# A change to a kernel

A Trainium2 kernel in raw Bass. Each change is traced through the code before it is run; then its result is given, and at the end why.

## The inputs

The reference program's inputs, by name, type and shape:

~~~text
x: float32 [128, 768]
src: int32 [2176]
dst: int32 [2176]
edge_attr_256: float32 [2176, 256]
L0_gnn_Wn: float32 [768, 768]
L0_gnn_bn: float32 [768]
L0_gnn_We: float32 [768, 256]
L0_gnn_be: float32 [768]
L0_gnn_W1: float32 [3, 768, 1536]
L0_gnn_b1: float32 [3, 768]
L0_gnn_ln_g: float32 [3, 768]
L0_gnn_ln_b: float32 [3, 768]
L0_gnn_W2: float32 [3, 768, 768]
L0_gnn_b2: float32 [3, 768]
L0_gnn_Wqkv: float32 [2304, 768]
L0_gnn_bqkv: float32 [2304]
L0_gnn_Wo: float32 [768, 768]
L0_gnn_bo: float32 [768]
L1_gnn_W: float32 [64, 64]
L1_gnn_attn_l: float32 [1, 12, 64]
L1_gnn_attn_r: float32 [1, 12, 64]
L1_gnn_W_res: float32 [64, 64]
L2_gnn_W1: float32 [768, 768]
L2_gnn_att_src1: float32 [768]
L2_gnn_att_dst1: float32 [768]
L2_gnn_b1: float32 [768]
L2_gnn_W2: float32 [768, 768]
L2_gnn_att_src2: float32 [768]
L2_gnn_att_dst2: float32 [768]
L2_gnn_b2: float32 [768]
L3_gnn_W1: float32 [768, 1024]
L3_gnn_a_src1: float32 [4, 256]
L3_gnn_a_dst1: float32 [4, 256]
L3_gnn_b1: float32 [1024]
L3_gnn_g1: float32 [1024]
L3_gnn_be1: float32 [1024]
L3_gnn_Wr1: float32 [768, 1024]
L3_gnn_br1: float32 [1024]
L3_gnn_W2: float32 [1024, 768]
L3_gnn_a_src2: float32 [1, 768]
L3_gnn_a_dst2: float32 [1, 768]
L3_gnn_b2: float32 [768]
L3_gnn_g2: float32 [768]
L3_gnn_be2: float32 [768]
L3_gnn_Wr2: float32 [1024, 768]
L3_gnn_br2: float32 [768]
~~~

## The kernel

This version passes the check below. Parts that the changes do not touch are left out, as marked.

~~~python
import concourse.bass as bass
from concourse import mybir
from contextlib import ExitStack
F32 = mybir.dt.float32
BF16 = mybir.dt.bfloat16
F32R = mybir.dt.float32r
I32 = mybir.dt.int32
ALU = mybir.AluOpType
ACT = mybir.ActivationFunctionType
AX = mybir.AxisListType
P = 128
D = 768
DE = 256
E = 2176
EC = E // P
KC = D // P
HALF = D // 2
HC = 3
LAYERS = 3
H0, DH = 8, 96
# ... lines 21 to 30 left out
U_WN, U_WE, U_LAYER, U_Q, U_K, U_V, U_WO, U_C1, U_C2 = 0, 3, 9, 36, 39, 42, 45, 48, 51
U_G1, U_R1, U_G2, U_R2, U_END = 54, 58, 62, 66, 70
# ... lines 33 to 39 left out
def layer_low(l, j):
    if j == REGION - 1:
        return "pool_low", 2 * l + 1
    if j == 1 and l > 0:
        return "pool_low", 2 * l
# ... lines 45 to 51 stand in the diff
    if u in POOL_LOWS:
        return "pool_late_low", POOL_LOWS.index(u) + 1
    return "late_low", [v for v in LATE if v not in POOL_LOWS].index(u) + 1
def high_place(u):
    if U_V <= u < U_V + 3:
        return (u - U_V) * UNIT
    if U_WO <= u < U_WO + 3:
        return (3 + u - U_WO) * UNIT
    if U_G1 <= u < U_R1:
        return (REGION + u - U_G1) * UNIT
    if U_G2 <= u < U_R2:
        return (u - U_G2) * UNIT
# ... lines 64 to 68 left out
ROWS = [
    [("bn", D)] + [("b1", LAYERS * D), ("b2", LAYERS * D)] + [("bo", D), ("c2b", D)],
    [("bqkv", 3 * D), ("g1b", D3), ("g2b", D), ("r2b", D), ("ln2b", D)],
# ... lines 72 to 85 left out
ATT_AT = {"c1": (0, 2 * D), "c2": (2 * D, 2 * D), "g1": (4 * D, 2 * D3), "g2": (4 * D + 2 * D3, 2 * D)}
CONV = {"c1": 0, "c2": 1, "g1": 2, "g2": 4}
CONV_H = {"c1": 0, "c2": 2, "g1": 4, "g2": 6}
W_START, W_WEIGHTS, W_EDGES, W_COUNTS, W_NORM, W_PROB, W_BLOCK, W_COPY, W_B1 = 6, 3, 3, 2, 10, 4, 12, 2, 6
DST = 32
TERMS = {"c1": 1, "c2": 2}
GAIN2_AT = 6 * D + 2 * D3
def gnn_kernel(nc, x_in, src_in, dst_in, edge_in, stream_in, cols_in, rows_in, blk_in, blka_in, att_in, out):
    ctx = ExitStack()
    with ctx:
# ... lines 96 to 98 left out
        def sem(name):
            if name not in sems:
                sems[name] = ctx.enter_context(nc.semaphore(name))
            return sems[name]
# ... lines 103 to 121 left out
        ident = sb("ident", [P, P])
        identb = sb("identb", [P, P], BF16)
# ... lines 124 to 128 left out
        cnt, edge_sum = graph_sum[:, 0:P], graph_sum[:, P:P + DE]
# ... lines 130 to 132 left out
        mask1 = sb("mask1", [P, 4, P], BF16)
# ... lines 134 to 138 left out
        actT = sb("actT", [P, KC, P])
        hidT, (bias_high,) = sb_under("hidT", [P, K3, P], [("bias_high", [P, D3], F32R)])
        norm, (first_high,) = sb_under("norm", [P, D3], [("first_high", [P, K3, P], F32R)])
        h_nat, (bias_low, ones_r) = sb_under("h_nat", [P, D3], [("bias_low", [P, D], F32R), ("ones_r", [P, D3 - D], F32R)])
        edge_sumT = hidT[:, KC:K3, :]
# ... lines 144 to 157 left out
        RG = 2 * H1 * P + 4 * D + 4 * H0 * P - D
        with nc.sbuf_tensor("edge_parts", [P, EC * (2 * P + DE)], F32R) as edge_parts:
            pass
        region, (_, act_parts) = sb_under("region", [P, RG], [
            ("region_head", [P, RG - 6 * D], F32), ("act_parts", [P, 6 * D], F32R)])
        deep_high, deep_low = (act_parts[:, i * D3:(i + 1) * D3].rearrange("p (k n) -> p k n", k=K3) for i in (1, 2))
        assert 3 * D3 <= 4 * D
        agg_high, agg_low, hid_high, hid_low, act_high, act_low = (
            act_parts[:, i * D:(i + 1) * D].rearrange("p (k n) -> p k n", k=KC) for i in range(6))
        act_highs = [act_high if l else first_high for l in range(LAYERS)]
        def part(at, n):
            return region[:, at:at + n]
# ... lines 170 to 176 left out
        rows_f, rows_r = part(TAIL, sum(ROW_COLS)), part(TAIL + sum(ROW_COLS), sum(ROW_COLS))
        colf = part(TAIL + 2 * sum(ROW_COLS), P)
        assert TAIL + 2 * sum(ROW_COLS) + P <= RG
        junk = [nodes[:, 0:HALF], nodes[:, HALF:D]]
        w_l = part(0, H1 * P).rearrange("p (h n) -> p h n", h=H1)
# ... lines 182 to 189 stand in the diff
        V0 = 12 * P
        att = {"c1": att_c1[:, :], "c2": pair[:, :, :].rearrange("p a n -> p (a n)")[:, 0:2 * D],
               "g1": part(V0, 2 * D3), "g2": part(V0 + 2 * D3, 2 * D)}
        gain2 = part(V0 + 2 * D3 + 2 * D, D)
        assert V0 + 2 * D3 + 3 * D <= RG - 6 * D + D3
        watt = {n: sb("watt_" + n, [P, KC, DST + 1]) for n in ("c1", "c2")}
# ... lines 196 to 198 left out
        bank = [ctx.enter_context(nc.psum_tensor(f"bank{i}", [P, 512], F32)) for i in range(8)]
        A, T, G = bank[0:4], bank[4:6], bank[6:8]
        NB = [G[0], G[1], A[0], A[1]]
        head_sum = [G[0], G[1], T[0]]
        QUAD = 4 * O1
        hidden_banks = [A[0:2] if l % 2 == 0 else G for l in range(LAYERS)]
        spare_banks = [G if l % 2 == 0 else A[0:2] for l in range(LAYERS)]
# ... lines 206 to 210 left out
        def _(sp):
# ... lines 212 to 262 left out
            for l in range(LAYERS - 1):
# ... lines 264 to 266 left out
                if l == 0:
                    load_vectors("c1")
# ... lines 269 to 272 left out
            for u in range(U_Q, U_V):
                layer_read(LAYERS - 1, u % REGION)
                load(unit_index(u), place(u), u % REGION)
            load_vectors("c2")
            sp.wait_ge(sem("hidden_proj"), 2 * LAYERS)
            for u in range(U_C1, U_C2):
                sp.wait_ge(sem(f"weights{u % REGION}_in"), 16 * (U_Q // REGION + (1 if u % REGION < PRELUDE else 0)))
                load(unit_index(u), place(u), u % REGION)
            for u in range(U_V, U_V + 3):
# ... lines 282 to 284 left out
            for u in range(U_C2, U_C2 + 3):
                follow(u)
            sp.wait_ge(sem("q_proj"), 2)
            for u in range(U_WO, U_WO + 3):
                follow(u)
            sp.wait_ge(sem("v_proj"), 2)
            for u in (*range(U_G1, U_G1 + 3), *range(U_G1 + 6, U_G1 + REGION)):
                follow(u)
            sp.wait_ge(sem("out_proj"), 2)
            for u in range(U_G1 + 3, U_G1 + 6):
# ... lines 295 to 307 left out
            for u in range(U_G1 + REGION, U_R2 + 1):
# ... lines 309 to 315 left out
        def _(pool):
# ... lines 317 to 324 left out
            for n in ("c1", "c2"):
# ... lines 326 to 332 left out
            def reciprocal_deviation(n):
                pool.wait_ge(sem("ln_var"), n + 1)
                pool.tensor_tensor(rstd[:, :], mv[:, 1:2], mhalf[:, :], ALU.pow).then_inc(sem("ln_rstd"), 1)
            def subtract_high(l, j):
                u = slice(j * UNIT, (j + 1) * UNIT)
                pool.wait_ge(sem("weight_high"), REGION * l + (j + 1))
                pool.tensor_tensor(lows_r[:, u], ring[:, u], highs_r[:, u].bitcast(F32), ALU.subtract
                                   ).then_inc(sem("pool_low"), 1)
            for l in range(LAYERS):
                reciprocal_deviation(l)
# ... lines 343 to 355 stand in the diff
        def _(pe):
            def keep_warm(bank_, n):
                for _ in range(n):
                    pe.matmul(bank_[:, :], warm[:, 0:P], warm[:, :], start=True, stop=True)
            def arrived(u, j):
                pe.wait_ge(sem(f"weights{j}_in"), 16 * (u // REGION + (1 if j < PRELUDE else 0)))
            def add_row(dst, name, at, n, start=False, stop=True, open_group=False):
                g, off = ROW_AT[name]
                b = ROW_BASE[g]
                return pe.matmul(dst[:, 0:n], ones3[b:b + 3, :], row3[b:b + 3, bass.ds(at + off, n)],
                                 start=start, stop=stop, skip_group_check=open_group)
            def first_rows(banks, name, at, w, stop=False):
                for half in range(2):
                    add_row(banks[half], name, at + half * w, w, start=True, stop=stop)
            def products(u0, bank_, lhsT, chunks, half, w, ks, ready=None, stop=False):
                for k in ks:
                    b = (half * chunks + k) * w
                    u = u0 + b // UNIT
                    if b % UNIT == 0 or k == ks[0]:
                        arrived(u, u % REGION)
                    if ready is not None:
                        ready(k)
# ... lines 378 to 381 left out
            def project(u0, banks, lhsT, chunks, done, row=None, at=0, more=None, w=HALF, ready=None):
                for half in range(2):
                    mm = products(u0, banks[half], lhsT, chunks, half, w, range(chunks),
                                  ready if half == 0 else None, stop=row is None)
                    if row is not None:
                        mm = add_row(banks[half], row, at + half * w, w)
                    mm.then_inc(sem(done), 1)
                    if more is not None:
                        more(half)
# ... lines 391 to 393 left out
            def late_products(u0, bank_, parts_, chunks, half, w, passes=("high", "low"), ready=None, ks=None,
                              stop=False, after_rows=False):
                high, low = parts_
                ks = range(chunks) if ks is None else ks
                for which in passes:
                    for k in ks:
                        b = (half * chunks + k) * w
                        u = u0 + b // UNIT
                        wh, wl = late_rounded(u, b % UNIT, w), place(u) + b % UNIT
                        if ready is not None:
                            ready(which, k)
                        if which == "high":
                            if (b % UNIT == 0 or k == ks[0]) and u in LATE:
                                pe.wait_ge(sem(low_signal(u)[0]), low_signal(u)[1])
                            elif b % UNIT == 0 or k == ks[0]:
                                layer_unit(LAYERS, u % REGION)
                            pe.matmul(bank_[:, 0:w], high[:, k, :], wh,
                                      start=(k == 0 and not after_rows), stop=False)
                            mm = pe.matmul(bank_[:, 0:w], high[:, k, :], rounded(wl, w), start=False, stop=False)
                        else:
                            mm = pe.matmul(bank_[:, 0:w], low[:, k, :], wh, start=False,
                                           stop=(stop and k == chunks - 1))
                return mm
            def late_project(u0, banks, parts_, done, row=None, at=0, ready=None, more=None):
                for half in range(2):
                    mm = late_products(u0, banks[half], parts_, KC, half, HALF, ready=ready if half == 0 else None,
                                       stop=row is None, after_rows=row is None)
                    if row is not None:
                        mm = add_row(banks[half], row, at + half * HALF, HALF)
                    mm.then_inc(sem(done), 1)
                    if more is not None:
                        more(half)
# ... lines 426 to 431 left out
            def halves_of_actT(n):
                def ready(k):
                    if k % HC == 0:
                        pe.wait_ge(sem("actT"), n + k // HC)
                return ready
            def transposes(src, banks, done, per=HC, n=KC):
                for c in range(n):
                    mm = pe.transpose(banks[c // per][:, (c % per) * P:(c % per + 1) * P],
# ... lines 440 to 468 left out
            pe.wait_ge(sem("ident"), 1)
# ... lines 470 to 494 left out
            pe.transpose(G[1][:, 0:P], cnt, ident[:, :]).then_inc(sem("graph_T"), 1)
            pe.transpose(G[0][:, 0:P], edge_sum[:, 0:P], ident[:, :])
            pe.transpose(G[0][:, P:2 * P], edge_sum[:, P:2 * P], ident[:, :]).then_inc(sem("graph_T"), 1)
# ... lines 498 to 516 left out
            def high_products(l, bank_, b0, xs, opens=False):
                for k, (high, _, ready, _) in enumerate(xs):
                    b = b0 + k * HALF
                    ready()
                    if b % UNIT == 0 or k == 0:
                        layer_unit(l, b // UNIT)
                    pe.matmul(bank_[:, 0:HALF], high, highs_r[:, b:b + HALF],
                              start=opens and k == 0, stop=True, skip_group_check=True)
                    mm = pe.matmul(bank_[:, 0:HALF], high, lows_r[:, b:b + HALF],
                                   start=False, stop=True, skip_group_check=True)
                return mm
            def low_products(bank_, b0, xs, ks):
                for k in ks:
                    _, low, _, ready = xs[k]
                    b = b0 + k * HALF
                    ready()
                    mm = pe.matmul(bank_[:, 0:HALF], low, highs_r[:, b:b + HALF],
                                   start=False, stop=True, skip_group_check=True)
                return mm
            def after(*waits):
                def ready():
                    for name, value in waits:
                        pe.wait_ge(sem(name), value)
                return ready
            def layer(l):
                xs = [(act_highs[l][:, k, :], act_low[:, k, :],
                       after(*([("act_high", 2 * l + (1 + k // HC))] if k % HC == 0 else [])),
                       after(*([("act_low", 2 * l + (1 + k // HC))] if k % HC == 0 else []))) for k in range(KC)]
# ... lines 545 to 547 left out
                for half in range(2):
                    b0 = half * 2 * KC * HALF
                    high_products(l, hidden_banks[l][half], b0, xs, opens=l == 0).then_inc(sem("hidden_read"), 1)
                    if l == 0:
                        pe.wait_ge(sem("rows_ready"), 48)
                        add_row(hidden_banks[l][half], "b1", half * HALF, HALF, open_group=True)
                    low_products(hidden_banks[l][half], b0, xs, range(2 * KC)).then_inc(sem("hidden_proj"), 1)
                first_rows(A[2:4], "b2", l * D, HALF, stop=True)
                if l + 1 < LAYERS:
                    first_rows(spare_banks[l], "b1", (l + 1) * D, HALF, stop=True)
                keep_warm(T[0], W_NORM - (5 if l + 1 < LAYERS else 3))
                for c in range(KC):
# ... lines 560 to 563 left out
                    if c < 2 and l + 1 < LAYERS:
                        mm = pe.matmul(chunk_bank[l][c], norm[:, c * P:(c + 1) * P], ident[:, :],
                                       start=False, stop=True, skip_group_check=True)
                    else:
                        mm = pe.transpose(chunk_bank[l][c], norm[:, c * P:(c + 1) * P], ident[:, :])
# ... lines 569 to 581 left out
            for half in range(2):
                if half == 1:
                    first_rows(A[0:2], "bqkv", 0, HALF)
                pe.wait_ge(sem("nodes"), 2 * LAYERS + half + 1)
                for c in range(HC):
                    cc = half * HC + c
                    mm = pe.transpose(T[half][:, c * P:(c + 1) * P], nodes[:, cc * P:(cc + 1) * P], ident[:, :])
                mm.then_inc(sem("actT_psum"), 1)
# ... lines 590 to 609 stand in the diff
                for h in range(4 * b, 4 * b + 4):
# ... lines 611 to 628 stand in the diff
                mm.then_inc(sem("attn_psum"), 1)
            for half in range(2):
                pe.wait_ge(sem("attended"), half + 1)
                for c in range(HC):
                    cc = half * HC + c
                    mm = pe.transpose(G[half][:, c * P:(c + 1) * P], norm[:, cc * P:(cc + 1) * P], ident[:, :])
                mm.then_inc(sem("attnT_psum"), 1)
            late_project(U_WO, A[2:4], (hid_high, hid_low), "out_proj", ready=
                         lambda which, k: pe.wait_ge(sem("attnT_" + which), k // HC + 1) if k % HC == 0 else None)
            def x_transposes(n):
                banks, filled = (G, A[2]) if n == 2 else (T, A[0] if n == 1 else G[0])
                if n == 2:
                    first_rows(T, "g1b", 0, 512, stop=True)
                keep_warm(filled, W_BLOCK + (2, 5, 0)[n])
                for half in range(2):
                    pe.wait_ge(sem("x_ready"), 2 * n + half + 1)
                    for c in range(HC):
                        cc = half * HC + c
                        mm = pe.transpose(banks[half][:, c * P:(c + 1) * P], x[:, cc * P:(cc + 1) * P], ident[:, :])
                    mm.then_inc(sem("actT_psum"), 1)
                keep_warm(filled, W_COPY)
            x_transposes(0)
            pe.wait_ge(sem("actT"), 6)
# ... lines 652 to 654 left out
            EB = [G[0], G[1], T[0]]
            for b in range(3):
                pe.matmul(EB[b][:, :], identb[:, :], mask1[:, :, :].rearrange("p h n -> p (h n)"),
                          start=True, stop=True)
                for h in range(4 * b, 4 * b + 4):
                    o = EB[b][:, (h % 4) * P:(h % 4 + 1) * P]
                    pe.matmul(o, w_l[:, h, :], actT[:, h // 2, :], start=False, stop=True, skip_group_check=True)
                    mm = pe.matmul(o, actT[:, h // 2, :], w_r[:, h, :], start=False, stop=True,
                                   skip_group_check=True)
                mm.then_inc(sem("b1_logits"), 1)
            for c in range(KC):
                mm = pe.matmul(A[c // HC][:, (c % HC) * P:(c % HC + 1) * P], actT[:, c, :], bd[:, 0:P],
# ... lines 667 to 669 left out
            for c in range(KC):
                pe.matmul(A[2 + c // 4][:, (c % 4) * P:(c % 4 + 1) * P], actT[:, c, :], bd[:, P:2 * P],
                          start=True, stop=True)
            AB = [A[0], A[1], T[1]]
            def head_transposes_back(b):
                pe.wait_ge(sem("ft"), min(b, 1) + 1)
                pe.wait_ge(sem("b1_weighted"), 4 * b + 4)
                for h in range(4 * b, 4 * b + 4):
                    mm = pe.transpose(AB[b][:, (h % 4) * P:(h % 4 + 1) * P], e12[:, h, :], ident[:, :])
                mm.then_inc(sem("b1_alphaT_psum"), 1)
            def aggregate_heads(b):
                pe.wait_ge(*((sem("b1_alphaT"), b) if b else (sem("b1_first_alphaT"), 1)))
                for h in range(4 * b, 4 * b + 4):
                    mm = pe.matmul(head_sum[b][:, (h % 4) * O1:(h % 4 + 1) * O1], alphaT12[:, h, :],
                                   h_nat[:, h * O1:(h + 1) * O1], start=True, stop=True)
# ... lines 685 to 687 left out
            keep_warm(T[1], 1)
            aggregate_heads(0)
            keep_warm(T[1], 1)
# ... lines 691 to 693 left out
            def terms(lhsT, name, ready=None):
                pe.wait_ge(sem(name + "_watt"), 1)
                for k in range(KC):
                    if ready is not None:
                        ready(k)
                    mm = pe.matmul(G[1][0:DST + 1, 0:P], watt[name][:, k, :], lhsT[:, k, :],
                                   start=(k == 0), stop=(k == KC - 1))
                mm.then_inc(sem("conv_terms"), 1)
            def logits(eb, heads, name):
                pe.wait_ge(sem("masks"), 2)
                pe.matmul(eb[:, 0:heads * P], identb[:, :], mask2[:, 0:heads, :].rearrange("p h n -> p (h n)"),
# ... lines 705 to 717 left out
            def convolve(u0, banks, lhsT, name):
                products(u0, banks[0], lhsT, KC, 0, HALF, range(KC), stop=True).then_inc(sem(name + "_proj"), 1)
# ... lines 720 to 722 left out
                products(u0, banks[1], lhsT, KC, 1, HALF, [KC - 1], stop=True).then_inc(sem(name + "_proj"), 1)
                pe.wait_ge(sem("conv_alphaT"), CONV[name] + 1)
            x_transposes(1)
            pe.wait_ge(sem("actT"), 8)
            terms(actT, "c1")
            convolve(U_C1, A[0:2], actT, "c1")
            for c in range(KC):
                if c % HC == 0:
                    pe.wait_ge(sem("conv_h"), CONV_H["c1"] + c // HC + 1)
# ... lines 732 to 737 left out
            for half in range(2):
                pe.wait_ge(sem("conv_h"), CONV_H["c2"] + half + 1)
                pe.matmul(A[half][:, 0:HALF], alphaT4[:, 0, :], h_nat[:, half * HALF:(half + 1) * HALF],
                          start=True, stop=False)
                add_row(A[half], "c2b", half * HALF, HALF).then_inc(sem("c2_agg"), 1)
# ... lines 743 to 773 left out
            late_products(U_G1, A[0], (act_high, act_low), KC, 0, 512, stop=True, ready=lambda which, k: pe.wait_ge(
# ... lines 775 to 777 left out
            late_products(U_G1, A[1], (act_high, act_low), KC, 1, 512, ["low"], stop=True).then_inc(sem("g1_proj"), 1)
            pe.wait_ge(sem("actT"), 10)
# ... lines 780 to 829 left out
            second_residual(1, ["low"]).then_inc(sem("r2_proj"), 1)
        @block.scalar
        def _(act):
            def copy_actT(n, banks=T):
                for half in range(2):
                    act.wait_ge(sem("actT_psum"), n + half + 1)
                    act.copy(actT[:, half * HC:(half + 1) * HC, :].rearrange("p k n -> p (k n)"),
                             banks[half][:, 0:HALF]).then_inc(sem("actT"), 1)
            def high_part(l, j):
                act.wait_ge(sem(f"weights{j}_in"), 16 * l + (32 if j < PRELUDE else 16))
                u = slice(j * UNIT, (j + 1) * UNIT)
                act.copy(highs_r[:, u], ring[:, u]).then_inc(sem("weight_high"), 1)
# ... lines 842 to 848 left out
            act.copy(ones_r[:, 0:P], onesf[:, :]).then_inc(sem("ones_r"), 1)
            copy_actT(0)
            act.wait_ge(sem("node_bias_in"), 32)
            act.copy(bias_high[0:1, 0:D], node_bias).then_inc(sem("bias_high"), 1)
            def feature_high(i):
                k = slice(EDGE_CUTS[i], EDGE_CUTS[i + 1])
                act.wait_ge(sem(f"edges{i}_in"), 16)
                act.copy(src_edge[:, k, P:P + DE], features[:, k, :]).then_inc(sem("features_high"), 1)
            def copy_nodes(half):
                act.wait_ge(sem("node_proj"), half + 1)
                act.copy(nodes[:, half * HALF:(half + 1) * HALF], A[half][:, 0:HALF]).then_inc(sem("nodes"), 1)
            def node_high(l, half):
                s = slice(half * HC, (half + 1) * HC)
                act.wait_ge(sem("actT_psum"), 2 * l + (3 + half))
                act.copy(act_highs[l][:, s, :].rearrange("p k n -> p (k n)"), T[half][:, 0:HALF]
                         ).then_inc(sem("act_high"), 1)
            def aggregate_high(l, half):
                s = slice(half * HC, (half + 1) * HC)
                act.wait_ge(sem("agg_full"), 2 * l + (half + 1))
                act.copy(agg_high[:, s, :].rearrange("p k n -> p (k n)"),
# ... lines 869 to 878 left out
            act.copy(graph_sum[:, :], A[2][:, 0:P + DE]).then_inc(sem("edge_sum"), 1)
            high_part(0, 1)
            act.wait_ge(sem("graph_T"), 2)
            act.copy(edge_sumT.rearrange("p k n -> p (k n)"), G[0][:, 0:2 * P]).then_inc(sem("edge_sumT"), 1)
            act.wait_ge(sem("wlr_psum"), 1)
            act.copy(degB[:, :], A[3][:, 0:P]).then_inc(sem("degB"), 1)
            act.copy(wlr[:, :], A[3][:, P:P + 2 * H1]).then_inc(sem("wlr"), 1)
            def layer(l):
# ... lines 887 to 902 left out
                for dst, done in ((hid_high, "hid_high"), (hidT, "hid_full")):
                    for c in range(KC):
                        act.wait_ge(sem("hidT_psum"), KC * l + (c + 1 if c < 2 else 4 if c < 4 else 6))
                        act.activation(dst[:, c, :], chunk_bank[l][c], ACT.Relu,
# ... lines 907 to 914 left out
            def high_copies(n, banks, dst, src_ready, done):
                for half in range(2):
                    act.wait_ge(sem(src_ready), n + half + 1)
                    act.copy(dst[:, half * HC:(half + 1) * HC, :].rearrange("p k n -> p (k n)"),
                             banks[half][:, 0:HALF]).then_inc(sem(done), 1)
            def late_high(u):
                act.wait_ge(sem(f"weights{u % REGION}_in"), 16 * (u // REGION + (1 if u % REGION < PRELUDE else 0)))
                act.copy(late_rounded(u, 0, UNIT), ring[:, place(u):place(u) + UNIT]
                         ).then_inc(sem("late_high"), 1)
            high_copies(2 * LAYERS + 2, T, act_high, "actT_psum", "act_high")
            copy_actT(2 * LAYERS + 2)
# ... lines 926 to 955 stand in the diff
                    s = slice(q * O1, (q + 1) * O1)
                    act.copy(w[s, 1 - q:H1:2, :], warm[s, 0:P].unsqueeze(1).broadcast_to([O1, H1 // 2, P])
                             ).then_inc(sem("w_lr"), 1)
                    act.copy(w[s, q:H1:2, :],
                             wlr[s, i * H1 + q:(i + 1) * H1:2].unsqueeze(2).broadcast_to([O1, H1 // 2, P])
                             ).then_inc(sem("w_lr"), 1)
            copy_actT(2 * LAYERS + 4)
            EB = [G[0], G[1], T[0]]
# ... lines 964 to 968 left out
            def copy_ft(b):
                act.wait_ge(sem("ft_psum"), b + 1)
                act.copy(h_nat[:, b * HALF:(b + 1) * HALF], A[b][:, 0:HALF]).then_inc(sem("ft"), 1)
# ... lines 972 to 983 left out
            def copy_alphas(b):
                act.wait_ge(sem("b1_alphaT_psum"), b + 1)
                act.copy(alphaT12[:, 4 * b:4 * b + 4, :].rearrange("p h n -> p (h n)"), AB[b][:, :]
# ... lines 987 to 999 left out
            for u in range(U_G1, U_G1 + 2):
                late_high(u)
            def copy_h(banks, w, half, name):
                act.wait_ge(sem(name + "_proj"), half + 1)
                act.copy(h_nat[:, half * w:(half + 1) * w], banks[half][:, 0:w]).then_inc(sem("conv_h"), 1)
            def raw_logits(heads, name):
                act.wait_ge(sem("conv_logits"), CONV[name] + 1)
                for h in range(heads):
                    if name in watt:
                        ins = act.copy(e4[:, h, :], G[0][:, h * P:(h + 1) * P])
                    else:
                        ins = act.activation(e4[:, h, :], G[0][:, h * P:(h + 1) * P], ACT.Identity,
# ... lines 1012 to 1018 left out
            def copy_alphaT(heads, name):
                act.wait_ge(sem("conv_alphaT_psum"), CONV[name] + 1)
                act.copy(alphaT4[:, 0:heads, :].rearrange("p h n -> p (h n)"), G[1][:, 0:heads * P]
                         ).then_inc(sem("conv_alphaT"), 1)
            copy_actT(2 * LAYERS + 6)
            late_high(U_G1 + 2)
            copy_h(A[0:2], HALF, 0, "c1")
            raw_logits(1, "c1")
            exponentials(1, "c1")
            copy_alphaT(1, "c1")
            copy_h(A[0:2], HALF, 1, "c1")
            for c in range(HC):
                act.wait_ge(sem("c1_agg"), HC)
                act.activation(hidT[:, c, :], T[0][:, c * P:(c + 1) * P], ACT.Relu,
                               bias=cols[:, COL_C1B + c:COL_C1B + c + 1]).then_inc(sem("c1_outT_a"), 1)
            late_high(U_G1 + 3)
            late_high(U_R2 + 1)
            copy_h(A[2:4], HALF, 0, "c2")
            raw_logits(1, "c2")
            exponentials(1, "c2")
# ... lines 1039 to 1084 left out
        def _(v):
# ... lines 1086 to 1088 left out
                ins.then_inc(sem("vector_step"), 1)
                v.wait_ge(sem("vector_step"), done[0])
            v.wait_ge(sem("iotas"), 2)
            v.tensor_scalar(ident[:, :], iota_i[:, 0:P], 0.0, None, ALU.is_equal).then_inc(sem("ident"), 1)
# ... lines 1093 to 1146 left out
            def node_low(l, half):
                v.wait_ge(sem("act_high"), 2 * l + (1 + half))
                v.tensor_tensor(half_of(act_low, half), T[half][:, 0:HALF],
                                half_of(act_highs[l], half).bitcast(F32),
                                ALU.subtract).then_inc(sem("act_low"), 1)
# ... lines 1152 to 1167 left out
            v.tensor_copy(cntT[:, :], G[1][:, 0:P]).then_inc(sem("cntT"), 1)
# ... lines 1169 to 1174 left out
            def layer(l):
# ... lines 1176 to 1205 left out
                for half in range(2):
                    v.wait_ge(sem("hid_full"), KC * l + HC * (half + 1))
                    v.tensor_tensor(half_of(hid_low, half), half_of(hidT, half),
# ... lines 1209 to 1220 left out
            def weigh(name, u0, blocks=range(2 * KC)):
                v.wait_ge(sem(name + "_att_in"), 16)
                for b in blocks:
                    half, k = b // KC, b % KC
                    u = u0 + b * HALF // UNIT
                    if b * HALF % UNIT == 0 or b == blocks[0]:
                        v.wait_ge(sem(f"weights{u % REGION}_in"),
                                  16 * (u // REGION + (1 if u % REGION < PRELUDE else 0)))
                    at = place(u) + b * HALF % UNIT
                    for i in range(2):
                        v.tensor_tensor_reduce(junk_of_two(), ring[:, at:at + HALF],
                                               att[name][:, i * D + half * HALF:i * D + (half + 1) * HALF], 1.0, 0.0,
                                               ALU.mult, ALU.add, wpart[:, i, half, k:k + 1]
                                               ).then_inc(sem("weighed"), 1)
                        weighed[0] += 1
                v.wait_ge(sem("weighed"), weighed[0])
                if blocks[-1] != 2 * KC - 1:
                    return
                v.wait_ge(sem("rows_zero"), 4)
                v.tensor_tensor(watt[name][:, :, 0:DST + 1:DST].rearrange("p k i -> p i k"), wpart[:, :, 0, :],
                                wpart[:, :, 1, :], ALU.add).then_inc(sem(name + "_watt"), 1)
                v.wait_ge(sem(name + "_watt"), 1)
            low_part(LAYERS, 2)
            v.wait_ge(sem("actT"), 4)
            low_copies(2 * LAYERS, T, act_high, act_low, "act_high", "act_low")
# ... lines 1246 to 1248 left out
            def scaled_q(half):
                v.wait_ge(sem("q_proj"), half + 1)
                v.tensor_scalar(q_nat[:, half * HALF:(half + 1) * HALF], A[half][:, 0:HALF], DH ** -0.5, None,
                                ALU.mult).then_inc(sem("q_nat"), 1)
            def late_low(u):
                v.wait_ge(sem("late_high"), LATE.index(u) + 1)
                v.tensor_tensor(rounded(place(u), UNIT), ring[:, place(u):place(u) + UNIT],
                                late_rounded(u, 0, UNIT).bitcast(F32), ALU.subtract
                                ).then_inc(sem("late_low"), 1)
            weigh("c1", U_C1, range(4))
            scaled_q(0)
            weigh("c1", U_C1, range(4, KC))
            scaled_q(1)
# ... lines 1262 to 1270 stand in the diff
                step(v.tensor_reduce(small[:, 16 + 4 * b:20 + 4 * b], sc, AX.X, ALU.max))
                v.tensor_tensor(prob[:, 4 * b:4 * b + 4, :], sc,
                                small[:, 16 + 4 * b:20 + 4 * b].unsqueeze(2).broadcast_to([P, 4, P]),
                                ALU.subtract).then_inc(sem("score_shift"), 1)
            for b in range(2):
# ... lines 1276 to 1287 stand in the diff
                                A[b][:, 0:HALF].rearrange("p (h n) -> p h n", h=4),
                                small[:, 32 + 4 * b:36 + 4 * b].unsqueeze(2).broadcast_to([P, 4, DH]),
                                ALU.mult).then_inc(sem("attended"), 1)
            def block_end(banks, name, n, weighed_between=()):
                for half in range(2):
                    v.wait_ge(sem(name), half + 1)
                    s = slice(half * HALF, (half + 1) * HALF)
                    step(v.tensor_tensor(x[:, s], banks[half][:, 0:HALF], x[:, s], ALU.add))
                    half_stats(half, x[:, s], D)
                    if half == 0 and weighed_between:
                        weigh("c2", U_C2, weighed_between)
                row_stats(n)
# ... lines 1300 to 1305 stand in the diff
            for i in range(2):
# ... lines 1307 to 1316 stand in the diff
                v.tensor_reduce(small[:, 16 + 4 * b:20 + 4 * b], e12[:, 4 * b:4 * b + 4, :], AX.X, ALU.max,
                                negate=True).then_inc(sem("b1_max"), 1)
            def head_sums(b):
                v.wait_ge(sem("b1_exp"), b + 1)
                for h in range(4 * b, 4 * b + 4):
                    v.tensor_tensor_reduce(e12[:, h, :], e12[:, h, :], cnt, 1.0, 0.0, ALU.mult, ALU.add,
                                           small[:, 32 + h:33 + h]).then_inc(sem("b1_weighted"), 1)
            head_maximum(0)
            step(v.tensor_tensor(cnt_self[:, :], cnt, ident[:, :], ALU.add))
            edge_mask(mask2, cnt_self[:, :])
# ... lines 1327 to 1356 left out
            late_low(U_G1)
            late_low(U_G1 + 1)
            def attention(heads, name, guard, in_logits=(), in_exponentials=(), weighed_in_logits=(),
                          under_logits=None):
                if name in watt:
                    v.wait_ge(sem("rows_one"), 2)
                    v.wait_ge(sem("conv_terms"), TERMS[name])
                    step(v.tensor_copy(pair_r[0:1, :], G[1][0:1, 0:P]))
                    ins = v.tensor_copy(pair_l[DST:DST + 1, :], G[1][DST:DST + 1, 0:P])
                elif heads == 1:
                    ins = v.tensor_scalar(diag4[:, 0, :], ident[:, :], small[:, 0:1], None, ALU.mult)
                else:
                    ins = v.tensor_tensor(diag4[:, :, :], ident[:, :].unsqueeze(1).broadcast_to([P, heads, P]),
                                          small[:, 0:heads].unsqueeze(2).broadcast_to([P, heads, P]), ALU.mult)
                ins.then_inc(sem("conv_diag"), 1)
                for u in in_logits:
                    late_low(u)
                if weighed_in_logits:
                    weigh("c2", U_C2, weighed_in_logits)
                if under_logits is not None:
                    under_logits()
                v.wait_ge(sem("conv_raw"), CONV[name] + 1)
                e = e4[:, 0:heads, :]
                step(leaky(e))
                v.tensor_reduce(small[:, 8:8 + heads], e, AX.X, ALU.max, negate=True).then_inc(sem("conv_max"), 1)
                for u in in_exponentials:
                    late_low(u)
                v.wait_ge(sem("conv_exp"), CONV[name] + 1)
                for h in range(heads):
                    ins = v.tensor_tensor_reduce(e4[:, h, :], e4[:, h, :], cnt_self[:, :], 1.0, 0.0, ALU.mult,
                                                 ALU.add, small[:, 12 + h:13 + h])
                    done[0] += 1
                    ins.then_inc(sem("vector_step"), 1)
                v.wait_ge(sem("vector_step"), done[0])
                if guard:
                    step(v.tensor_scalar(small[:, 12:12 + heads], small[:, 12:12 + heads], 1e-16, None, ALU.add))
                step(v.reciprocal(small[:, 16:16 + heads], small[:, 12:12 + heads]))
                for h in range(heads):
                    ins = v.tensor_scalar(e4[:, h, :], e4[:, h, :], small[:, 16 + h:17 + h], None, ALU.mult)
                ins.then_inc(sem("conv_alpha"), 1)
            def terms_of(heads, name, w, halves=range(2)):
                v.wait_ge(sem(name + "_att_in"), 16)
                o = 2 * w // heads if heads > 1 else w
                for half in halves:
                    v.wait_ge(sem("conv_h"), CONV_H[name] + half + 1)
                    for i in range(2):
                        for h in range(w // o):
                            at = half * (w // o) + h
                            v.tensor_tensor_reduce(junk_of_two()[:, 0:o], h_nat[:, at * o:(at + 1) * o],
                                                   att[name][:, 2 * w * i + at * o:2 * w * i + (at + 1) * o],
                                                   1.0, 0.0, ALU.mult, ALU.add,
                                                   small[:, i * heads + at:i * heads + at + 1] if heads > 1 else
                                                   small[:, 20 + 2 * half + i:21 + 2 * half + i]
                                                   ).then_inc(sem("weighed"), 1)
                            weighed[0] += 1
# ... lines 1412 to 1419 stand in the diff
                v.tensor_scalar(hidT[:, cc, :], T[1][:, c * P:(c + 1) * P],
                                cols[:, COL_C1B + cc:COL_C1B + cc + 1], 0.0, ALU.add, ALU.max
                                ).then_inc(sem("c1_outT_b"), 1)
            attention(1, "c2", False, in_logits=(U_G1 + 3, U_R2 + 1))
            late_low(U_R2 + 2)
            block_end(A[0:2], "c2_agg", LAYERS + 2)
            v.wait_ge(sem("x_ready"), 6)
            v.wait_ge(sem("actT"), 10)
            low_copies(2 * LAYERS + 2, G, act_high, act_low, "act_high", "act_low")
            late_low(U_R2 + 3)
            def pair_diagonals(p):
                h = 2 * p
                v.tensor_tensor(diag4[:, h:h + 2, :], ident[:, :].unsqueeze(1).broadcast_to([P, 2, P]),
# ... lines 1433 to 1446 left out
                    ins.then_inc(sem("vector_step"), 1)
                v.wait_ge(sem("vector_step"), done[0])
# ... lines 1449 to 1456 left out
            late_low(U_G2)
# ... lines 1458 to 1463 left out
            for half in range(2):
                v.wait_ge(sem("g1_agg"), half + 1)
                half_stats(half, T[half][:, :], D3)
                if half == 0:
                    late_low(U_G2 + 1)
# ... lines 1469 to 1471 left out
            def deep_sum(dst, c):
                return v.scalar_tensor_tensor(dst, A[2 + c // 4][:, (c % 4) * P:(c % 4 + 1) * P],
                                              cols[:, COL_R1B + c:COL_R1B + c + 1], hidT[:, c, :], ALU.add, ALU.add)
# ... lines 1475 to 1488 left out
            late_low(U_R2)
            terms_of(1, "g2", HALF)
            attention(1, "g2", True)
# ... lines 1492 to 1564 left out
~~~

## The check

Each version is built for the chip and then run in the instruction-level simulator with its race detector on. The run must end, and the outputs must be finite and agree with the reference within bounds. A version can fail by a data race, a semaphore race, a deadlock, NaN or inf, wrong values, a read of memory that it has not written, or a refusal by the build. The simulator fills memory that was never written with NaN and refuses most reads of bytes that still belong to an earlier tile.

## Change 1, to the kernel above

~~~diff
--- before.py
+++ after.py
@@ -45,7 +45,7 @@
     order = [0, 1, 2] if l == 0 else [0, 2]
     order += [3, 4, 5, 6, 7]
     return "weight_low", (7 * l + 1 if l else 0) + order.index(j) + 1
-POOL_LOWS = [U_G2 + 2, U_G2 + 3]
+POOL_LOWS = [U_WO + 2, U_G2 + 2, U_G2 + 3]
 LATE = [*range(U_V, U_V + 3), *range(U_WO, U_WO + 3), *range(U_G1, U_R1), *range(U_R2 + 1, U_END),
         *range(U_G2, U_R2), U_R2]
 def low_signal(u):
@@ -182,8 +182,8 @@
         w_r = part(H1 * P, H1 * P).rearrange("p (h n) -> p h n", h=H1)
         A0 = 2 * H1 * P
         q_nat, k_nat, v_nat = (part(A0 + i * D, D) for i in range(3))
-        qT, kT, prob, probT = (part(A0 + 3 * D + i * H0 * P, H0 * P).rearrange("p (h n) -> p h n", h=H0)
-                               for i in range(4))
+        qT, kT = (part(A0 + 3 * D + i * H0 * P, H0 * P).rearrange("p (h n) -> p h n", h=H0) for i in range(2))
+        prob, probT = hidT, h_nat[:, :].rearrange("p (h n) -> p h n", h=H0)
         e12 = part(A0, H1 * P).rearrange("p (h n) -> p h n", h=H1)
         alphaT12 = part(A0 + H1 * P, H1 * P).rearrange("p (h n) -> p h n", h=H1)
         e4, diag4, alphaT4 = (part(i * 4 * P, 4 * P).rearrange("p (h n) -> p h n", h=4) for i in range(3))
@@ -343,13 +343,16 @@
                 subtract_high(l, REGION - 1)
                 pool.wait_ge(sem("hid_low"), 2 * (l + 1))
                 subtract_high(l + 1, 1)
-            for n in range(LAYERS, LAYERS + 4):
-                reciprocal_deviation(n)
-            for u in POOL_LOWS:
+            def subtract_late(u):
                 pool.wait_ge(sem("late_high"), LATE.index(u) + 1)
                 pool.tensor_tensor(rounded(place(u), UNIT), ring[:, place(u):place(u) + UNIT],
                                    late_rounded(u, 0, UNIT).bitcast(F32), ALU.subtract
                                    ).then_inc(sem("pool_late_low"), 1)
+            subtract_late(U_WO + 2)
+            for n in range(LAYERS, LAYERS + 4):
+                reciprocal_deviation(n)
+            for u in range(U_G2 + 2, U_G2 + 4):
+                subtract_late(u)
             for n in range(LAYERS + 4, LAYERS + 6):
                 reciprocal_deviation(n)
         @block.tensor
@@ -590,20 +593,32 @@
             late_project(U_Q, A[0:2], (act_high, act_low), "q_proj", ready=
                          lambda which, k: pe.wait_ge(sem("act_" + which), 2 * LAYERS + k // HC + 1)
                          if k % HC == 0 else None)
-            project(U_K, A[2:4], actT, KC, "k_proj", "bqkv", D, ready=halves_of_actT(3))
             def head_transposes(src, banks, done):
                 for h in range(H0):
                     mm = pe.transpose(banks[h // 4][0:DH, (h % 4) * P:(h % 4 + 1) * P],
                                       src[:, h * DH:(h + 1) * DH], ident[:, :])
                     if h % 4 == 3:
                         mm.then_inc(sem(done), 1)
-            def between(half):
+            def transposed_q(half):
                 if half == 0:
                     pe.wait_ge(sem("q_nat"), 2)
                     head_transposes(q_nat, T, "qT_psum")
-                    pe.wait_ge(sem("k_nat"), 2)
-                    head_transposes(k_nat, A[0:2], "kT_psum")
-            late_project(U_V, G, (act_high, act_low), "v_proj", "bqkv", 2 * D, more=between)
+            project(U_K, A[2:4], actT, KC, "k_proj", "bqkv", D, ready=halves_of_actT(3), more=transposed_q)
+            def values(half, passes, ks=None):
+                return late_products(U_V, G[half], (act_high, act_low), KC, half, HALF, passes, ks=ks)
+            def value_row(half):
+                add_row(G[half], "bqkv", 2 * D + half * HALF, HALF).then_inc(sem("v_proj"), 1)
+            def prob_transposes(b):
+                pe.wait_ge(sem("prob"), b + 1)
+                for h in range(4 * b, 4 * b + 4):
+                    mm = pe.transpose(T[b][:, (h % 4) * P:(h % 4 + 1) * P], prob[:, h, :], ident[:, :])
+                mm.then_inc(sem("probT_psum"), 1)
+            values(0, ["high"], range(HC))
+            pe.wait_ge(sem("k_nat"), 2)
+            head_transposes(k_nat, A[0:2], "kT_psum")
+            values(0, ["high"], range(HC, KC))
+            values(0, ["low"])
+            value_row(0)
             for b in range(2):
                 pe.wait_ge(sem("qT"), b + 1)
                 pe.wait_ge(sem("kT"), b + 1)
@@ -611,18 +626,16 @@
                     mm = pe.matmul(A[2 + b][:, (h % 4) * P:(h % 4 + 1) * P], qT[0:DH, h, :], kT[0:DH, h, :],
                                    start=True, stop=True)
                 mm.then_inc(sem("scores"), 1)
-            pe.wait_ge(sem("v_nat"), 2)
-            for b in range(2):
-                keep_warm(G[0], 2 * W_PROB if b == 0 else W_PROB // 2)
-                pe.wait_ge(sem("prob"), b + 1)
-                for h in range(4 * b, 4 * b + 4):
-                    mm = pe.transpose(T[b][:, (h % 4) * P:(h % 4 + 1) * P], prob[:, h, :], ident[:, :])
-                mm.then_inc(sem("probT_psum"), 1)
-                if b == 0:
-                    pe.wait_ge(sem("score_shift"), 2)
-                    first_rows(A[2:4], "bo", 0, HALF)
+            values(1, ["high"])
+            prob_transposes(0)
+            values(1, ["low"])
+            value_row(1)
+            prob_transposes(1)
+            pe.wait_ge(sem("score_shift"), 2)
+            first_rows(A[2:4], "bo", 0, HALF)
             for b in range(2):
                 pe.wait_ge(sem("probT"), b + 1)
+                pe.wait_ge(sem("v_nat"), b + 1)
                 for h in range(4 * b, 4 * b + 4):
                     mm = pe.matmul(A[b][:, (h % 4) * DH:(h % 4 + 1) * DH], probT[:, h, :],
                                    v_nat[:, h * DH:(h + 1) * DH], start=True, stop=True)
@@ -926,30 +939,38 @@
             act.wait_ge(sem("q_proj"), 2)
             for u in range(U_V, U_V + 3):
                 late_high(u)
-            for half in range(2):
+            def copy_k(half):
                 act.wait_ge(sem("k_proj"), half + 1)
                 act.copy(k_nat[:, half * HALF:(half + 1) * HALF], A[2 + half][:, 0:HALF]).then_inc(sem("k_nat"), 1)
-            for u in range(U_WO, U_WO + 3):
-                late_high(u)
-            for b in range(2):
-                act.wait_ge(sem("qT_psum"), b + 1)
-                act.copy(qT[0:DH, 4 * b:4 * b + 4, :].rearrange("p h n -> p (h n)"), T[b][0:DH, :]
-                         ).then_inc(sem("qT"), 1)
-            for b in range(2):
-                act.wait_ge(sem("kT_psum"), b + 1)
-                act.copy(kT[0:DH, 4 * b:4 * b + 4, :].rearrange("p h n -> p (h n)"), A[b][0:DH, :]
-                         ).then_inc(sem("kT"), 1)
-            for half in range(2):
+            def copy_v(half):
                 act.wait_ge(sem("v_proj"), half + 1)
                 act.copy(v_nat[:, half * HALF:(half + 1) * HALF], G[half][:, 0:HALF]).then_inc(sem("v_nat"), 1)
-            for b in range(2):
+            def copy_heads(dst, banks, name):
+                for b in range(2):
+                    act.wait_ge(sem(name + "_psum"), b + 1)
+                    act.copy(dst[0:DH, 4 * b:4 * b + 4, :].rearrange("p h n -> p (h n)"), banks[b][0:DH, :]
+                             ).then_inc(sem(name), 1)
+            def exponential(b):
                 act.wait_ge(sem("score_shift"), b + 1)
                 pb = prob[:, 4 * b:4 * b + 4, :].rearrange("p h n -> p (h n)")
                 act.activation(pb, pb, ACT.Exp).then_inc(sem("prob"), 1)
-            act.wait_ge(sem("probT_psum"), 1)
-            act.copy(probT[:, 0:4, :].rearrange("p h n -> p (h n)"), T[0][:, :]).then_inc(sem("probT"), 1)
-            act.wait_ge(sem("probT_psum"), 2)
-            act.copy(probT[:, 4:8, :].rearrange("p h n -> p (h n)"), T[1][:, :]).then_inc(sem("probT"), 1)
+            def copy_prob(b):
+                act.wait_ge(sem("probT_psum"), b + 1)
+                act.copy(probT[:, 4 * b:4 * b + 4, :].rearrange("p h n -> p (h n)"), T[b][:, :]
+                         ).then_inc(sem("probT"), 1)
+            copy_k(0)
+            copy_heads(qT, T, "qT")
+            copy_k(1)
+            late_high(U_WO)
+            copy_heads(kT, A[0:2], "kT")
+            late_high(U_WO + 1)
+            copy_v(0)
+            late_high(U_WO + 2)
+            exponential(0)
+            exponential(1)
+            copy_prob(0)
+            copy_v(1)
+            copy_prob(1)
             high_copies(0, G, hid_high, "attnT_psum", "attnT_high")
             for i, w in enumerate((w_l, w_r)):
                 for q in range(2):
@@ -1262,9 +1283,8 @@
             weigh("c1", U_C1, range(KC, KC + 1))
             for u in range(U_V, U_V + 3):
                 late_low(u)
-            weigh("c1", U_C1, range(KC + 1, 2 * KC))
-            for u in range(U_WO, U_WO + 2):
-                late_low(u)
+            weigh("c1", U_C1, range(KC + 1, KC + 4))
+            late_low(U_WO)
             for b in range(2):
                 v.wait_ge(sem("scores"), b + 1)
                 sc = A[2 + b][:, :].rearrange("p (h n) -> p h n", h=4)
@@ -1276,12 +1296,10 @@
                 v.wait_ge(sem("prob"), b + 1)
                 step(v.tensor_reduce(small[:, 24 + 4 * b:28 + 4 * b], prob[:, 4 * b:4 * b + 4, :], AX.X, ALU.add))
             step(v.reciprocal(small[:, 32:40], small[:, 24:32]))
-            late_low(U_WO + 2)
-            v.tensor_copy(identb[:, :], ident[:, :]).then_inc(sem("identb"), 1)
+            late_low(U_WO + 1)
             def edge_mask(m, edges):
                 v.tensor_scalar(m[:, :, :], edges.unsqueeze(1).broadcast_to([P, 4, P]), 0.5, MASKED,
                                 ALU.is_lt, ALU.mult).then_inc(sem("masks"), 1)
-            edge_mask(mask1, cnt)
             for b in range(2):
                 v.wait_ge(sem("attn_psum"), b + 1)
                 v.tensor_tensor(norm[:, b * HALF:(b + 1) * HALF].rearrange("p (h n) -> p h n", h=4),
@@ -1300,6 +1318,8 @@
                 for half in range(2):
                     s = slice(half * HALF, (half + 1) * HALF)
                     normalise(x[:, s], x[:, s]).then_inc(sem("x_ready"), 1)
+            v.tensor_copy(identb[:, :], ident[:, :]).then_inc(sem("identb"), 1)
+            edge_mask(mask1, cnt)
             low_copies(0, G, hid_high, hid_low, "attnT_high", "attnT_low")
             v.wait_ge(sem("blk_in"), 16)
             v.wait_ge(sem("bd_zero"), 1)
@@ -1307,10 +1327,10 @@
                 for q in range(2):
                     v.tensor_copy(bd[q * O1:(q + 1) * O1, i * P + q * O1:i * P + (q + 1) * O1],
                                   blk[q * O1:(q + 1) * O1, i * O1:(i + 1) * O1]).then_inc(sem("bd"), 1)
-            weigh("c2", U_C2, range(1))
-            block_end(A[2:4], "out_proj", LAYERS, range(1, 3))
+            weigh("c1", U_C1, range(KC + 4, 2 * KC))
+            block_end(A[2:4], "out_proj", LAYERS, range(0, 2))
             v.wait_ge(sem("x_ready"), 2)
-            weigh("c2", U_C2, range(3, 7))
+            weigh("c2", U_C2, range(2, 6))
             def head_maximum(b):
                 v.wait_ge(sem("b1_raw"), b + 1)
                 step(leaky(e12[:, 4 * b:4 * b + 4, :]))
@@ -1412,8 +1432,8 @@
                 v.wait_ge(sem("weighed"), weighed[0])
                 if heads == 1:
                     step(v.tensor_tensor(small[:, 0:2], small[:, 20:22], small[:, 22:24], ALU.add))
-            attention(1, "c1", False, in_logits=(U_G1 + 2,), weighed_in_logits=range(7, 9))
-            weigh("c2", U_C2, range(9, 2 * KC))
+            attention(1, "c1", False, in_logits=(U_G1 + 2,), weighed_in_logits=range(6, 8))
+            weigh("c2", U_C2, range(8, 2 * KC))
             for c in range(HC):
                 cc = HC + c
                 v.wait_ge(sem("c1_agg"), KC)
~~~

### Trace

1. The diff, in order.
- `POOL_LOWS` gains `U_WO + 2` (unit 47), renumbering `late_low` and `pool_late_low`.
- `prob` moves to `hidT` and `probT` to `h_nat`, leaving `region`.
- Pool: `subtract_late(U_WO + 2)` precedes `reciprocal_deviation(3)`; units 64 and 65 follow as before.
- PE: q transposes go inside the K projection; V is split into `values` pieces around k transposes, scores and prob transposes; `keep_warm` calls go; `v_nat` is waited per half.
- Act: the attention copies are reordered, with U_WO highs spread among them.
- Vector: two `c1` weigh blocks, `late_low(U_WO + 1)`, `identb` and `mask1` move later; the `c2` weigh ranges shift by one.

2. Numbering. `LATE` begins 42, 43, 44, 45, 46, 47, 54. Without 47, `low_signal(54)` is `late_low` 6. Vector issues 42, 43, 44, 45, 46, then `late_low(U_G1)`: the sixth. Later calls 55, 56, 57, 67, 68, 69, 62, 63, 66 follow list order. Pool issues 47, 64, 65 as values 1, 2, 3, matching `POOL_LOWS.index(u) + 1`. Numbers agree.

3. Pool's operands. `LATE.index(47)` is 5, so it waits for `late_high` 6. Act still issues 42 to 47 in order, and each `late_high` waits for the weights, so the ring bytes have arrived. The low slot's earlier readers were the Q products; act passed `q_proj` 2 before its first late high. PE's wait for unit 47 becomes `pool_late_low` 1. GpSimd reads and writes SBUF only. The body of `follow`, which reloads ring slots, is left out; whether it uses `low_signal` for the old occupant cannot be read.

4. Why buffers move: addresses. RG = 3072 + 3072 + 4096 - 768 = 9472; `act_parts` starts at 4864. hid_high is 6400..7168, hid_low 7168..7936, act_high 7936..8704, act_low 8704..9472. qT is 5376..6400 and kT 6400..7424. Old prob was 7424..8448 and probT 8448..9472, which would destroy act_high and act_low under the delayed `values(1, ...)`. In the new placement no attention write before the last V product reaches 7936. qT and kT cover only agg and hid parts, whose layer readers preceded Q.

5. Is `hidT` free for prob? `edge_parts` aside, its shape [P, K3, P] must hold eight heads: `D3` columns serve two 512-wide banks, so K3 = 8. Its last layer writers are the act `hid_full` activations, which vector waits for before reading it for hid_low; vector then writes prob later in its own stream. `edge_sumT` and `bias_high` were read by PE before the layers. The next writer is `c1_outT_a`, behind `c1_agg`, after PE's prob transposes and, through `attended`, vector's sums. Those sums also wait on `prob`.

6. Is `h_nat` free for probT? It is [P, 1024], eight heads of 128. `bias_low` and `ones_r` belong to the initial projections, long before `probT_psum`. `copy_ft` overwrites it only after `ft_psum`, issued on PE after the attention products and `attended`. No stale reader remains.

7. PE, first part. `late_project(U_Q)` fills A[0:2]. K half 0 waits `actT` 3 and 4, so act's copies from T have finished; `act_low` waited in Q covers vector's T reads. Then `transposed_q(0)` waits `q_nat` 2 and overwrites T. Could that wait hang? Vector reaches both `scaled_q` calls with only U_C1 weights and `q_proj`, neither behind K. Act copies k half 0, takes qT_psum 1 and 2, then waits `k_proj` 2: the same order as PE's increments.

8. V products. UNIT is 1536, four 384-column blocks. Half 0 with ks 0..2 waits unit 42 and starts the group; ks 3..5 waits unit 42 again at k = 3 and unit 43 at k = 4. Half 1 waits unit 43 at k = 0 and unit 44 at k = 2. Low passes follow the high waits. Only k = 0 of the high pass carries `start`; the row closes it. The k transposes inserted between write A[0:2], so by the Trainium skill's PSUM page their clearing stays in other banks. A[0:2] is free after `q_nat` 2.

9. Cycle question: does act wait for something PE delays? Act: kT (from k transposes), high 46, `copy_v(0)` (row 0, before scores), high 47, exponentials. PE needs qT 2 and kT 2 for scores, both earlier on act. Vector needs `late_high` 4 for `late_low(45)`, issued before the kT copies, then shifts scores. PE's `prob_transposes(0)` waits exponential 0, which does not need `v_proj` 2. `copy_prob(0)` waits `probT_psum` 1, `copy_v(1)` waits `v_proj` 2, `copy_prob(1)` waits `probT_psum` 2: PE's order exactly. The SP queue's printed `v_proj` wait stands after the U_WO loads, so highs 45 to 47 do not wait on it in the printed lines.

10. PSUM reuse. Scores enter A[2:4] after `k_nat` 2, waited before the k transposes. T[b] is rewritten by prob after qT 2. `first_rows(A[2:4], "bo")` follows `score_shift` 2. Attention writes A[b] after `probT`, which act issues after both kT copies. It needs v_nat columns 0..383 for heads 0..3 and 384..767 for heads 4..7, matching `v_nat` b + 1. `attnT` overwrites G after `v_nat` 2, already taken.

11. Vector's moves. c1 blocks are now 0..3, 4..5, 6, 7..9, 10..11: complete, all before c2 touches the shared `wpart`; the final c1 call waits `c1_watt`. c2 blocks are 0..1, 2..5, 6..7, 8..11: complete. Could U_C1's ring bytes go before blocks 10..11? PE's c1 convolution reads those bytes after waiting `c1_watt`, so any reload ordered after it is also after vector. `late_low(46)` after exponentials waits `late_high` 5 and precedes the output projection without needing it.

12. `identb` and `mask1` now follow `attended`; the printed PE reader of both is the b1 loop after `x_transposes(0)`, whose `x_ready` follows them on vector. Its explicit waits are left out, but both producers keep their increments and order.

13. Weighing. The riskiest change is prob written while V products still read act_high and act_low; the line `prob, probT = hidT, ...` closes it, with `pe.wait_ge(sem("v_nat"), b + 1)` covering the split V. The residue is the unseen `follow` and its treatment of unit 47. No printed line yields a fault, so the forecast is a pass.

Verdict before the run: it passes the check (chance of passing: 80 in 100).

### Result

The version passed the check. It also gave the right result on a Trainium2 chip.

## Why change 1 passed

A near version failed with a data race:

~~~text
RaceCondition: Single-core race (core 0)
WRITE(region) without proper synchronization with prior op READ(act_parts) which is PE instruction #597, but this WRITE is only synchronized with PE instructions through #595.
Prior Instruction I-1117 :  PE Matmult out=[dt.float32@bank7_set:[[512, 128], [1, 384]]] in=[dt.float32r@lows_set+11520:[[13824, 128], [1, 384]], dt.float32r@act_parts_set+3072:[[4608, 128], [1, 128]]] start_tensor_calc=False stop_tensor_calc=False tile_size=(128, 128) tile_position=(0, 0) 
[cut]
~~~

From that version to this one:

~~~diff
--- before.py
+++ after.py
@@ -183,6 +183,6 @@
         A0 = 2 * H1 * P
         q_nat, k_nat, v_nat = (part(A0 + i * D, D) for i in range(3))
-        qT, kT, prob, probT = (part(A0 + 3 * D + i * H0 * P, H0 * P).rearrange("p (h n) -> p h n", h=H0)
-                               for i in range(4))
+        qT, kT = (part(A0 + 3 * D + i * H0 * P, H0 * P).rearrange("p (h n) -> p h n", h=H0) for i in range(2))
+        prob, probT = hidT, h_nat[:, :].rearrange("p (h n) -> p h n", h=H0)
         e12 = part(A0, H1 * P).rearrange("p (h n) -> p h n", h=H1)
         alphaT12 = part(A0 + H1 * P, H1 * P).rearrange("p (h n) -> p h n", h=H1)
~~~

The delicate place is the score shift. PE issues `values(1, ["high"])` after the scores, so those V products read `act_high` while Vector, released by `scores`, writes `prob`. Nothing printed orders those products before that write. What keeps it right is `prob, probT = hidT, h_nat[:, :].rearrange("p (h n) -> p h n", h=H0)`.

The near version kept `prob` in `region`. With RG = 9472, `act_parts` starts at 4864, so `act_high` is 7936..8704. The old `prob` was 7424..8448, and its heads 4 to 7 were 7936..8448.

The message's read fits. `act_parts_set+3072` is chunk 0 of `act_high`, out is bank7, G[1], and `lows_set+11520` is unit 43 at 10752 + 768, the offset of half 1, chunk 0. PE #597 is thus likely that chunk's second high-pass product. The writer is not named; likely it is Vector's second shift into `prob`, whose `scores` wait would cover PE only through #595.

The deciding rule comes from code and message: a wait covers PE only up to the incrementing instruction. Before the change the old addresses were safe, because `late_project(U_V, ...)` issued all V products before the scores, so `scores` covered them too. The near version on a chip: not run.

The trace in hindsight. The forecast was right. Step 4 decided it: its address sums show the old `prob` over `act_high`, and the near run confirms the half-1 V products as the exposed reader.

Step 7 is false in "with only U_C1 weights and q_proj": `weigh` also waits `v.wait_ge(sem(name + "_att_in"), 16)`, here `c1_att_in`.

The simulator pass settles the doubt of steps 3 and 13 over `follow` and unit 47. Step 5 (PE's reads of `edge_sumT` and `bias_high`), step 6 (those of `bias_low` and `ones_r`) and step 11 (the reload of U_C1's bytes) also rested on left-out lines.

To carry over. When matrix products are moved behind the instruction whose semaphore releases another engine, compute the addresses of that engine's output against the operands of the moved products, aliased views included.
